# A change to a kernel

A Trainium2 kernel in Tile for eight cores. Each change is traced through the code before it is run; then its result is given, and at the end why.

## The inputs

From the reference program:

~~~python
kernel_name = 'mk_flamingo_gated_d1_seqx_r8_330a80'
~~~

The reference program's inputs, by name, type and shape, before any split over the cores:

~~~text
x: bfloat16 [8, 128, 128]
ctx_1024: bfloat16 [8, 128, 128]
g_xattn: bfloat16 [1]
g_ffn: bfloat16 [1]
L0_xattn_Wq: bfloat16 [128, 128]
L0_xattn_Wk: bfloat16 [128, 128]
L0_xattn_Wv: bfloat16 [128, 128]
L0_xattn_Wo: bfloat16 [128, 128]
L0_ffn_ln_gamma: bfloat16 [128]
L0_ffn_ln_beta: bfloat16 [128]
L0_ffn_router_w: bfloat16 [8, 128]
L0_ffn_gate_up_w: bfloat16 [8, 768, 128]
L0_ffn_down_w: bfloat16 [8, 128, 384]
L0_ffn_shared_gate_up_w: bfloat16 [256, 128]
L0_ffn_shared_down_w: bfloat16 [128, 128]
~~~

## The kernel

This version passes the check below.

~~~python
import concourse.bass as bass
import concourse.tile as tile
from concourse import mybir
from concourse.libnrt import (
    PhysicalAddress,
    get_dma_mask_from_physical,
    logical_to_physical_core_id,
)
F32 = mybir.dt.float32
F32R = mybir.dt.float32r
BF16 = mybir.dt.bfloat16
U32 = mybir.dt.uint32
ACT = mybir.ActivationFunctionType
ALU = mybir.AluOpType
AX = mybir.AxisListType
B = 8
S = 128
D = 128
E = 8
EPS = 1e-5
NEG = -1e9
SCALE = 8 ** -0.5
FOLD = float((1.0 + EPS) ** -0.5)
def input_shard_spec():
    return {
        "x": (("core_a", "core_b", "hbm"), None, None),
        "ctx_1024": (("core_a", "core_b", "hbm"), None, None),
    }
def kernel(tc: tile.TileContext, ins: dict, outs: list) -> None:
    nc = tc.nc
    out = outs[0]
    s, g, sp = nc.scalar, nc.gpsimd, nc.sync
    with tc.sbuf_pool(name="cst", bufs=1) as cst, tc.psum_pool(name="ps", bufs=1) as ps:
        def bank(tag, shape, dt, name):
            return ps.tile(shape, dt, name=name, tag=tag)
        def sb(shape, dt, name):
            return cst.tile(shape, dt, name=name)
        near = sb([96, 512], BF16, "near")
        far = sb([128, 512], BF16, "far")
        mine = sb([128, 128], BF16, "mine")
        with tc.manual_schedule():
            _compute(tc, ins, nc, bank, sb, mine)
        arrived = [tc.alloc_semaphore("arrived_near"), tc.alloc_semaphore("arrived_far")]
        gathered = [tc.alloc_semaphore("gathered_near"), tc.alloc_semaphore("gathered_far")]
        sent = tc.alloc_semaphore("sent")
        with tc.tile_critical(done={(gathered[0], 1): [near], (gathered[1], 1): [far, mine]}):
            for arm in g.switch_core_id(n=128):
                rank = arm.logical % 8
                root = PhysicalAddress.from_phys(
                    logical_to_physical_core_id(arm.logical - rank, arm.node_id_4), arm.pa.node_id)
                total = [0, 0]
                for r in range(1, 8):
                    src = PhysicalAddress.from_phys(
                        logical_to_physical_core_id(arm.logical - rank + r, arm.node_id_4), arm.pa.node_id)
                    m = get_dma_mask_from_physical(src.phys, root.phys)
                    half, slot = (0, near[32 * r - 32:32 * r, :]) if r < 4 else (1, far[32 * r - 128:32 * r - 96, :])
                    total[half] += 4 * m.bit_count()
                    if r == rank:
                        for a in range(4):
                            g.remote_dma(
                                slot[:, 128 * a:128 * a + 128], mine[32 * a:32 * a + 32, :],
                                remote_sem=arrived[half], local_sem=sent,
                                pid=root.pnc, routing_id=root.rid, dma_engine_mask=m)
                        g.memset(near[:].bitcast(F32), 0.0).then_inc(gathered[0], 1)
                        g.memset(far[:].bitcast(F32), 0.0).then_inc(gathered[1], 1)
                        g.wait_ge(sent, 4 * m.bit_count())
                if rank == 0:
                    g.wait_ge(arrived[0], total[0])
                    g.nop().then_inc(gathered[0], 1)
                    g.wait_ge(arrived[1], total[1])
                    g.nop().then_inc(gathered[1], 1)
        s.dma_start(out=out[0].rearrange("(p a) d -> a p d", a=4), in_=mine[:])
        sp.dma_start(out=out[1:4].rearrange("r (p a) d -> (r p) (a d)", a=4), in_=near[:])
        sp.dma_start(out=out[4:8].rearrange("r (p a) d -> (r p) (a d)", a=4), in_=far[:])
def _compute(tc, ins, nc, bank, sb, mine):
    v, s, g, pe, sp = nc.vector, nc.scalar, nc.gpsimd, nc.tensor, nc.sync
    x_sb = sb([128, 128], BF16, "x_sb")
    ctx_sb = sb([128, 128], BF16, "ctx_sb")
    wq = sb([128, 128], BF16, "wq")
    wk_ = sb([128, 128], BF16, "wk_")
    wv = sb([128, 128], BF16, "wv")
    wo = sb([128, 128], BF16, "wo")
    rw = sb([8, 128], BF16, "rw")
    vecs = sb([128, 4], BF16, "vecs")
    gb = sb([128, 128], BF16, "gb")
    brow = sb([1, 128], BF16, "brow")
    sp.dma_start(out=x_sb[:], in_=ins["x"][0])
    s.dma_start(out=ctx_sb[:], in_=ins["ctx_1024"][0])
    s.preload_act_table_set("natural_log_exp_and_others")
    s.dma_start(out=rw[:], in_=ins["L0_ffn_router_w"][:, :])
    sp.dma_start(out=wk_[:], in_=ins["L0_xattn_Wk"][:, :])
    sp.dma_start(out=wv[:], in_=ins["L0_xattn_Wv"][:, :])
    with nc.allow_non_contiguous_dma(reason="per-partition vectors"):
        sp.dma_start(out=vecs[:, 0:1], in_=ins["L0_ffn_ln_gamma"][:].unsqueeze(1))
    dif = sb([128, 128], F32, "dif")
    g.iota(dif[:], pattern=[[1, 128]], base=0, channel_multiplier=-1, allow_small_or_imprecise_dtypes=True)
    g.dma_start(out=wq[:], in_=ins["L0_xattn_Wq"][:, :])
    with nc.allow_non_contiguous_dma(reason="per-partition vectors"):
        g.dma_start(out=vecs[:, 2:3], in_=ins["g_xattn"][:].partition_broadcast(128))
        g.dma_start(out=vecs[:, 3:4], in_=ins["g_ffn"][:].partition_broadcast(128))
        g.dma_start(out=wo[:], in_=ins["L0_xattn_Wo"][:, :])
        g.dma_start(out=vecs[:, 1:2], in_=ins["L0_ffn_ln_beta"][:].unsqueeze(1))
        g.dma_start(out=gb[:], in_=ins["L0_ffn_ln_gamma"][:].partition_broadcast(128))
        g.dma_start(out=brow[:], in_=ins["L0_ffn_ln_beta"][:].unsqueeze(0))
    guT = sb([128, 1, 6144], BF16, "guT")
    sguT = sb([128, 1, 256], BF16, "sguT")
    dnT = sb([128, 3, 1024], BF16, "dnT")
    sdnT = sb([128, 1, 128], BF16, "sdnT")
    gu = ins["L0_ffn_gate_up_w"][:, :, :].rearrange("e f d -> (e f) d")
    dn = ins["L0_ffn_down_w"][:, :, :].rearrange("e d f -> (e d) f")
    for kind, i in (("h", 0), ("g", 0), ("d", 0), ("g", 1), ("g", 2), ("g", 3), ("s", 0), ("d", 1)):
        if kind == "g":
            sp.dma_start_transpose(out=guT[:, :, 1536 * i:1536 * i + 1536], in_=gu[1536 * i:1536 * i + 1536, :])
        elif kind == "d":
            sp.dma_start_transpose(out=dnT[:, :, 512 * i:512 * i + 512], in_=dn[512 * i:512 * i + 512, :])
        elif kind == "h":
            sp.dma_start_transpose(out=sguT[:], in_=ins["L0_ffn_shared_gate_up_w"][:, :])
        else:
            sp.dma_start_transpose(out=sdnT[:], in_=ins["L0_ffn_shared_down_w"][:, :])
    epst = sb([128, 1], F32, "epst")
    ident = sb([128, 128], BF16, "ident")
    neg_ident = sb([128, 128], BF16, "neg_ident")
    perm = sb([128, 128], BF16, "perm")
    mask_qk = sb([128, 128], BF16, "mask_qk")
    mask_kq = sb([128, 128], BF16, "mask_kq")
    sel = sb([128, 4], F32, "sel")
    vf = sb([128, 4, 4, 8], F32, "vf")
    vxp = sb([128, 2, 4, 160], BF16, "vxp")
    ones_e = sb([128, 4, 32], BF16, "ones_e")
    mean_c = sb([128, 1], BF16, "mean_c")
    ones_r = sb([1, 128], BF16, "ones_r")
    oner = sb([1, 128], F32, "oner")
    epsr = sb([1, 1], F32, "epsr")
    identr = sb([128, 128], F32R, "identr")
    gbf = sb([128, 128], F32, "gbf")
    xw = sb([128, 144], F32R, "xw")
    v.memset(epst[:], EPS)
    v.memset(mean_c[:], 1.0 / 128)
    v.memset(ones_r[:], 1.0)
    v.memset(oner[:], 1.0)
    v.memset(epsr[:], EPS * EPS / (1.0 + EPS))
    dif_p = dif[:].rearrange("k (p a) -> k a p", a=4)
    v.tensor_scalar(
        out=perm[:].rearrange("k (a p) -> k a p", a=4), in0=dif_p, scalar1=0.0, scalar2=None, op0=ALU.is_equal)
    v.tensor_scalar(out=mask_qk[:], in0=dif[:], scalar1=0.0, scalar2=NEG, op0=ALU.is_gt, op1=ALU.mult)
    v.tensor_scalar(out=ident[:], in0=dif[:], scalar1=0.0, scalar2=None, op0=ALU.is_equal)
    v.tensor_scalar(
        out=mask_kq[:].rearrange("k (a p) -> k a p", a=4), in0=dif_p, scalar1=0.0, scalar2=NEG,
        op0=ALU.is_lt, op1=ALU.mult)
    v.tensor_scalar(out=neg_ident[:], in0=ident[:], scalar1=-1.0, scalar2=None, op0=ALU.mult)
    v.tensor_scalar(out=xw[:, 0:128], in0=ident[:], scalar1=-1.0 / 128, scalar2=None, op0=ALU.add)
    v.tensor_reduce(
        out=sel[:].unsqueeze(2), in_=ident[:].rearrange("p (g j c) -> p j g c", g=4, j=4),
        axis=AX.XY, op=ALU.max)
    v.memset(ones_e[:], 0.0)
    for b in range(4):
        v.memset(ones_e[:, b, 8 * b:8 * b + 8], 1.0)
    v.memset(vxp[:, :, :, 0:128], 0.0)
    io = sb([128, 8], F32, "io")
    g.iota(io[:], pattern=[[1, 8]], base=0, channel_multiplier=0, allow_small_or_imprecise_dtypes=True)
    g.tensor_copy(out=identr[:], in_=ident[:])
    g.remote_dma_hostgen_rebase()
    sps = []
    for gi in range(4):
        t = bank(f"A{gi}", [128, 4, 128], F32, f"sps{gi}")
        pe.matmul(t[:], lhsT=perm[:], rhs=mask_qk[:].unsqueeze(1).to_broadcast([128, 4, 128]), start=True, stop=False)
        sps.append(t)
    stp = {}
    ST_BANK = {0: "B0", 1: "B2", 2: "B3", 3: "B1"}
    def st_bank(gi):
        stp[gi] = bank(ST_BANK[gi], [128, 4, 128], F32, f"stp{gi}")
    def st_mask(gi, j0=0, j1=4):
        pe.matmul(
            stp[gi][:, j0:j1, :], lhsT=ident[:],
            rhs=mask_kq[:].unsqueeze(1).to_broadcast([128, j1 - j0, 128]), start=j0 == 0, stop=False)
    def keep_warm(t, n):
        for _ in range(n):
            pe.matmul(t[:, 0, :], lhsT=ident[:], rhs=mask_qk[:], start=True, stop=True)
    pcw = bank("B0", [128, 2, 128], BF16, "pcw")
    pwq = bank("B1", [128, 128], BF16, "pwq")
    pxn = bank("B2", [128, 128], F32, "pxn")
    pk = bank("B3", [128, 4, 128], F32, "pk")
    st = sb([128, 6], F32, "st")
    mv = sb([128, 2], F32, "mv")
    rstd = sb([128, 1], F32, "rstd")
    xn = sb([128, 128], BF16, "xn")
    cT = sb([128, 2, 128], BF16, "cT")
    wqT = sb([128, 128], BF16, "wqT")
    wvT = sb([128, 128], BF16, "wvT")
    wo_p = sb([128, 128], F32R, "wo_p")
    ow = sb([128, 392], F32R, "ow")
    vecf = sb([128, 2], F32, "vecf")
    rwT = sb([128, 8], F32R, "rwT")
    rwTg = sb([128, 8], F32R, "rwTg")
    betb = sb([128, 128], F32R, "betb")
    xnT = sb([128, 128], BF16, "xnT")
    kx = sb([128, 4, 128], BF16, "kx")
    qT = sb([128, 128], BF16, "qT")
    tg = sb([128, 2], F32, "tg")
    v.bn_stats(out=st[:], in_=x_sb[:])
    v.bn_aggr(out=mv[:], in_=st[:])
    s.activation(out=rstd[:], in_=mv[:, 1:2], func=ACT.Ln, bias=epst[:])
    s.activation(out=rstd[:], in_=rstd[:], func=ACT.Exp, scale=-0.5)
    v.tensor_scalar(out=xn[:], in0=x_sb[:], scalar1=mv[:, 0:1], scalar2=rstd[:], op0=ALU.subtract, op1=ALU.mult)
    pe.transpose(pcw[:, 0, :], ctx_sb[:], ident[:])
    keep_warm(pk, 1)
    pe.transpose(pcw[:, 1, :], wk_[:], ident[:])
    s.copy(out=cT[:], in_=pcw[:])
    keep_warm(pk, 1)
    pe.transpose(pwq[:], wq[:], ident[:])
    s.copy(out=wqT[:], in_=pwq[:])
    keep_warm(pk, 2)
    prw = bank("B0", [128, 8], F32, "prw")
    pe.matmul(prw[:], lhsT=rw[:], rhs=ident[0:8, 0:8], start=True, stop=True)
    s.copy(out=rwT[:], in_=prw[:])
    pe.matmul(pxn[:], lhsT=xn[:], rhs=perm[:], start=True, stop=True)
    pe.matmul(pk[:, 0, :], lhsT=cT[:, 1, :], rhs=cT[:, 0, :], start=True, stop=True)
    s.copy(out=xnT[:], in_=pxn[:])
    v.tensor_tensor(
        out=kx[:],
        in0=pk[:, 0, :].unsqueeze(1).to_broadcast([128, 4, 128]),
        in1=sel[:].unsqueeze(2).to_broadcast([128, 4, 128]),
        op=ALU.mult,
    )
    pwv = bank("B1", [128, 128], BF16, "pwv")
    pe.transpose(pwv[:], wv[:], ident[:])
    s.copy(out=wvT[:], in_=pwv[:])
    st_bank(0)
    st_mask(0, 0, 3)
    pq = bank("B2", [128, 128], F32, "pq")
    pe.matmul(pq[:], lhsT=wqT[:], rhs=xnT[:], start=True, stop=True)
    st_mask(0, 3, 4)
    st_bank(3)
    st_mask(3, 0, 3)
    s.activation(out=tg[:], in_=vecs[:, 2:4], func=ACT.Exp, scale=2.0)
    s.copy(out=qT[:], in_=pq[:])
    v.tensor_scalar(out=tg[:], in0=tg[:], scalar1=1.0, scalar2=None, op0=ALU.add)
    v.reciprocal(out=tg[:], in_=tg[:])
    v.tensor_scalar(out=tg[:], in0=tg[:], scalar1=-2.0, scalar2=1.0, op0=ALU.mult, op1=ALU.add)
    v.tensor_scalar(
        out=wo_p[:].rearrange("p (j g c) -> p j g c", g=4, j=4),
        in0=wo[:].rearrange("p (g j c) -> p j g c", g=4, j=4), scalar1=tg[:, 0:1], scalar2=None, op0=ALU.mult)
    pv_ = bank("B3", [128, 128], F32, "pv_")
    pe.matmul(pv_[:], lhsT=cT[:, 0, :], rhs=wvT[:], start=True, stop=True)
    s.copy(out=vf[:], in_=pv_[:].rearrange("p (g j c) -> p j g c", g=4, j=4))
    vhi = vxp[:, 0].rearrange("p j (g c) -> p j g c", c=40)[:, :, :, 0:8]
    vlo = vxp[:, 1].rearrange("p j (g c) -> p j g c", c=40)[:, :, :, 0:8]
    g.tensor_copy(out=vecf[:], in_=vecs[:, 0:2])
    g.tensor_scalar(out=vecf[:, 0:1], in0=vecf[:, 0:1], scalar1=FOLD, scalar2=None, op0=ALU.mult)
    g.tensor_tensor(out=rwTg[:], in0=rwT[:], in1=vecf[:, 0:1].to_broadcast([128, 8]), op=ALU.mult)
    g.tensor_copy(out=betb[:], in_=vecf[:, 1:2].to_broadcast([128, 128]))
    g.tensor_copy(out=vhi, in_=vf[:])
    g.tensor_tensor(out=vlo, in0=vf[:], in1=vhi, op=ALU.subtract)
    mrow = sb([128, 16], BF16, "mrow")
    pT = sb([128, 16, 128], BF16, "pT")
    for gi in range(4):
        r = slice(32 * gi, 32 * gi + 32)
        pe.matmul(sps[gi][:], lhsT=qT[r, :], rhs=kx[r], start=False, stop=True, tile_position=(32 * gi, 0))
    st_mask(3, 3, 4)
    st_bank(1)
    st_mask(1)
    st_bank(2)
    st_mask(2)
    for j in range(4):
        for gi in range(4):
            r = slice(32 * gi, 32 * gi + 32)
            pe.matmul(
                stp[gi][:, j, :], lhsT=kx[r, j, :], rhs=qT[r, :], start=False, stop=False,
                tile_position=(32 * gi, 0))
    HALVES = {gi: [(0, 4)] for gi in range(4)}
    for gi in range(4):
        for j0, j1 in HALVES[gi]:
            v.tensor_reduce(
                out=mrow[:, 4 * gi + j0:4 * gi + j1], in_=sps[gi][:, j0:j1, :], axis=AX.X, op=ALU.max)
    def sub_max_pe(gi, j0=0, j1=4):
        for j in range(j0, j1):
            h = 4 * gi + j
            pe.matmul(
                stp[gi][:, j, :], lhsT=mrow[:, h:h + 1].to_broadcast([128, 128]), rhs=neg_ident[:],
                start=False, stop=j == 3)
    def sub_max_act(gi, j0=0, j1=4):
        s.activation(
            out=pT[:, 4 * gi + j0:4 * gi + j1, :], in_=stp[gi][:, j0:j1, :], func=ACT.Exp, scale=SCALE)
    def sub_max(gi):
        for half in HALVES[gi]:
            sub_max_pe(gi, *half)
            sub_max_act(gi, *half)
    den = bank("A1", [128, 128], F32, "den")
    num = bank("A2", [128, 128], F32, "num")
    acc = bank("A3", [128, 128], F32, "acc")
    def pv(gi):
        for part in range(3):
            for j in range(4):
                r = slice(32 * j, 32 * j + 32)
                p = pT[:, 4 * gi + j, :]
                if part == 0:
                    pe.matmul(
                        den[r, :], lhsT=ones_e[:, gi, :], rhs=p, start=gi == 0, stop=gi == 3,
                        tile_position=(0, 32 * j))
                else:
                    pe.matmul(
                        num[r, :], lhsT=vxp[:, part - 1, j, 32 * gi:32 * gi + 32], rhs=p,
                        start=gi == 0 and part == 1, stop=gi == 3 and part == 2, tile_position=(0, 32 * j))
    htg = sb([128, 2], F32, "htg")
    sub_max_pe(0)
    pwc = bank("A0", [128, 16], F32, "pwc")
    pe.matmul(pwc[:, 0:8], lhsT=xw[:, 0:128], rhs=rwTg[:], start=True, stop=True)
    pe.matmul(pwc[:, 8:16], lhsT=betb[:], rhs=rwT[:], start=True, stop=True)
    sub_max_act(0)
    s.copy(out=xw[:, 128:144], in_=pwc[:])
    g.tensor_scalar(out=htg[:], in0=tg[:, 1:2].to_broadcast([128, 2]), scalar1=0.5, scalar2=None, op0=ALU.mult)
    g.tensor_scalar(out=gbf[:], in0=gb[:], scalar1=FOLD, scalar2=None, op0=ALU.mult)
    sub_max(1)
    sub_max(2)
    pwo = bank("A0", [128, 392], F32, "pwo")
    pe.matmul(pwo[:, 0:136], lhsT=wo_p[:], rhs=xw[:, 0:136], start=True, stop=True)
    pe.matmul(pwo[:, 136:264], lhsT=x_sb[:], rhs=perm[:], start=True, stop=True)
    pe.matmul(pwo[:, 264:392], lhsT=wo_p[:], rhs=identr[:], start=True, stop=True)
    sub_max(3)
    pv(0)
    pv(1)
    pv(2)
    s.copy(out=ow[:, 0:264], in_=pwo[:, 0:264])
    warm = bank("B0", [128, 4, 128], F32, "warm")
    pv(3)
    x1T = bank("B2", [128, 128], F32, "x1T")
    x1 = bank("B1", [128, 136], F32, "x1")
    pe.matmul(acc[:], lhsT=perm[:], rhs=x_sb[:], start=True, stop=False)
    pe.matmul(x1T[:], lhsT=xw[:, 0:128], rhs=ow[:, 136:264], start=True, stop=False)
    pe.matmul(x1[:], lhsT=ow[:, 136:264], rhs=xw[:, 0:136], start=True, stop=False)
    keep_warm(warm, 5)
    oT = sb([128, 128], F32R, "oT")
    lden = sb([128, 128], F32, "lden")
    rden = sb([128, 128], F32, "rden")
    s.activation(out=lden[:], in_=den[:], func=ACT.Ln)
    s.activation(out=rden[:], in_=lden[:], func=ACT.Exp, scale=-1.0)
    v.tensor_tensor(out=oT[:], in0=num[:], in1=rden[:], op=ALU.mult)
    s.copy(out=ow[:, 264:392], in_=pwo[:, 264:392])
    sq = sb([128, 128], BF16, "sq")
    rs = sb([128, 1], F32, "rs")
    xg = sb([128, 128], BF16, "xg")
    drs = sb([128, 128], BF16, "drs")
    lg = sb([128, 8], F32, "lg")
    mx = sb([128, 8], F32, "mx")
    nT = sb([128, 128], BF16, "nT")
    sdnS = sb([128, 128], BF16, "sdnS")
    var = bank("A1", [128, 1], F32, "var")
    pn = bank("A2", [128, 128], F32, "pn")
    pe.matmul(var[:], lhsT=oner[:], rhs=epsr[:], start=True, stop=False)
    keep_warm(warm, 2)
    pe.matmul(x1T[:], lhsT=ow[:, 0:128], rhs=oT[:], start=False, stop=True)
    s.activation(out=sq[:], in_=x1T[:], func=ACT.Square)
    pe.matmul(x1[:], lhsT=oT[:], rhs=ow[:, 0:136], start=False, stop=True)
    v.tensor_tensor(out=xg[:], in0=x1[:, 0:128], in1=gbf[:], op=ALU.mult)
    pe.matmul(acc[:], lhsT=oT[:], rhs=ow[:, 264:392], start=False, stop=False)
    pe.matmul(pn[:], lhsT=brow[:], rhs=ones_r[:], start=True, stop=False)
    pe.matmul(var[:], lhsT=sq[:], rhs=mean_c[:], start=False, stop=True)
    s.activation(out=rs[:], in_=var[:], func=ACT.Ln)
    s.activation(out=rs[:], in_=rs[:], func=ACT.Exp, scale=-0.5)
    s.preload_act_table_set("silu_and_others")
    keep_warm(warm, 12)
    v.tensor_scalar(out=drs[:], in0=ident[:], scalar1=rs[:], scalar2=None, op0=ALU.mult)
    pe.matmul(pn[:], lhsT=xg[:], rhs=drs[:], start=False, stop=True)
    v.scalar_tensor_tensor(
        out=lg[:], in0=x1[:, 128:136], scalar=rs[:], in1=xw[:, 136:144], op0=ALU.mult, op1=ALU.add)
    v.max(out=mx[:], in_=lg[:])
    v.tensor_copy(out=nT[:], in_=pn[:])
    order = [(e, b) for e in range(6) for b in range(3)] + [(8, 0)] + [(e, b) for e in (6, 7) for b in range(3)]
    steps, at = [], 0
    for n in (2, 4, 4, 4, 4, 4, 3):
        steps.append(order[at:at + n])
        at += n
    last = {e: max(i for i, st_ in enumerate(steps) for x in st_ if x[0] == e) for e in range(9)}
    ypa = bank("A1", [128, 4, 128], F32, "ypa")
    ypb = bank("A2", [128, 4, 128], F32, "ypb")
    gps, ups, hs, sgs, ybf = {}, {}, {}, {}, {}
    dc = sb([128, 6, 128], BF16, "dc")
    comb = sb([128, 8], F32, "comb")
    def proj(i, half):
        if i >= len(steps):
            return
        n = len(steps[i])
        tag = ("B2", "B1", "A0")[i % 3] if half == 0 else ("B3", "B0", "B3", "B0", "B3", "B0", "B1")[i]
        t = bank(tag, [128, n, 128], F32, f"gu{half}_{i}")
        for k, (e, b) in enumerate(steps[i]):
            if e == 8:
                w = sguT[:, 0, 128 * half:128 * half + 128]
            else:
                c0 = e * 768 + half * 384 + b * 128
                w = guT[:, 0, c0:c0 + 128]
            pe.matmul(t[:, k, :], lhsT=w, rhs=nT[:], start=True, stop=True)
        (ups if half else gps)[i] = t
    def silu(i):
        if i >= len(steps):
            return
        sgs[i] = sb([128, len(steps[i]), 128], F32, f"sg{i}")
        s.activation(out=sgs[i][:], in_=gps[i][:], func=ACT.Silu)
    def hmul(i):
        hs[i] = sb([128, len(steps[i]), 128], BF16, f"h{i}")
        v.tensor_tensor(out=hs[i][:], in0=ups[i][:], in1=sgs[i][:], op=ALU.mult)
    yps = {}
    SLOT = {0: (0, 0), 1: (0, 1), 2: (1, 0), 3: (1, 1), 4: (0, 2), 5: (2, 0), 6: (1, 2), 7: (0, 3)}
    def yslot(e):
        b, k = SLOT[e]
        return (ypa, ypb, yps.get(5))[b][:, k, :]
    def down(i):
        for k, (e, b) in enumerate(steps[i]):
            if e == 8:
                pe.matmul(acc[:], lhsT=hs[i][:, k, :], rhs=sdnS[:], start=False, stop=False)
            else:
                pe.matmul(
                    yslot(e), lhsT=hs[i][:, k, :], rhs=dnT[:, b, e * 128:e * 128 + 128], start=b == 0, stop=b == 2)
    def yevac(e, n=2):
        b, k = SLOT[e]
        t = sb([128, n, 128], BF16, f"y{e}")
        s.copy(out=t[:], in_=(ypa, ypb, yps.get(5))[b][:, k:k + n, :])
        for i in range(n):
            ybf[e + i] = t[:, i, :]
    def accum(e, stop=False):
        pe.matmul(acc[:], lhsT=dc[:, e, :], rhs=ybf[e], start=False, stop=stop)
    proj(0, 0)
    proj(0, 1)
    proj(1, 0)
    proj(1, 1)
    ix = sb([128, 8], U32, "ix")
    nb = sb([128, 1], F32, "nb")
    th = sb([128, 8], F32, "th")
    dn_ = sb([128, 8], F32, "dn_")
    ex = sb([128, 8], F32, "ex")
    zs = sb([128, 1], F32, "zs")
    cc = sb([128, 1], F32, "cc")
    u = sb([128, 1], F32, "u")
    ixf = sb([128, 2], F32, "ixf")
    ca = sb([128, 8], F32, "ca")
    cb = sb([128, 8], F32, "cb")
    ms = sb([128, 8], F32, "ms")
    md = sb([128, 8], F32, "md")
    v.tensor_scalar(out=nb[:], in0=mx[:, 0:1], scalar1=-0.5, scalar2=None, op0=ALU.mult)
    v.max_index(out=ix[:], in_max=mx[:], in_values=lg[:])
    s.activation(out=th[:], in_=mx[:], func=ACT.Tanh, scale=0.5, bias=nb[:])
    silu(0)
    v.tensor_scalar(out=dn_[:], in0=th[:], scalar1=-1.0, scalar2=1.0, op0=ALU.mult, op1=ALU.add)
    v.reciprocal(out=dn_[:], in_=dn_[:])
    proj(2, 0)
    silu(1)
    g.tensor_copy(out=ixf[:], in_=ix[:, 0:2])
    g.tensor_scalar(out=ca[:], in0=io[:], scalar1=ixf[:, 0:1], scalar2=htg[:, 0:1], op0=ALU.is_equal, op1=ALU.mult)
    g.tensor_scalar(out=cb[:], in0=io[:], scalar1=ixf[:, 1:2], scalar2=htg[:, 0:1], op0=ALU.is_equal, op1=ALU.mult)
    g.tensor_tensor(out=ms[:], in0=ca[:], in1=cb[:], op=ALU.add)
    g.tensor_tensor(out=md[:], in0=ca[:], in1=cb[:], op=ALU.subtract)
    hmul(0)
    v.scalar_tensor_tensor(out=ex[:], in0=th[:], scalar=1.0, in1=dn_[:], op0=ALU.add, op1=ALU.mult, accum_out=zs[:])
    proj(3, 0)
    proj(2, 1)
    silu(2)
    hmul(1)
    down(0)
    proj(4, 0)
    silu(3)
    v.tensor_scalar(out=cc[:], in0=ex[:, 1:2], scalar1=-0.5, scalar2=0.5, op0=ALU.mult, op1=ALU.add)
    v.reciprocal(out=zs[:], in_=zs[:])
    proj(5, 0)
    proj(3, 1)
    down(1)
    hmul(2)
    s.activation(out=u[:], in_=cc[:], func=ACT.Tanh, scale=zs[:])
    silu(4)
    v.scalar_tensor_tensor(out=comb[:], in0=md[:], scalar=u[:], in1=ms[:], op0=ALU.mult, op1=ALU.add)
    g.tensor_tensor(out=sdnS[:], in0=sdnT[:, 0, :], in1=tg[:, 1:2].to_broadcast([128, 128]), op=ALU.mult)
    for e in range(0, 6, 2):
        g.tensor_tensor(
            out=dc[:, e:e + 2, :], in0=ident[:].unsqueeze(1).to_broadcast([128, 2, 128]),
            in1=comb[:, e:e + 2].unsqueeze(2).to_broadcast([128, 2, 128]), op=ALU.mult)
    hmul(3)
    yevac(0)
    proj(4, 1)
    down(2)
    silu(5)
    proj(6, 0)
    proj(5, 1)
    hmul(4)
    proj(6, 1)
    down(3)
    silu(6)
    hmul(5)
    yevac(2)
    yps[5] = bank("A0", [128, 1, 128], F32, "yp5")
    accum(0)
    accum(1)
    down(4)
    hmul(6)
    yevac(4, 1)
    yevac(5, 1)
    accum(2)
    accum(3)
    down(5)
    accum(4)
    accum(5, stop=True)
    prev = sb([128, 128], F32, "prev")
    part = sb([128, 128], F32, "part")
    s.copy(out=prev[:], in_=acc[:])
    down(6)
    v.scalar_tensor_tensor(out=part[:], in0=yslot(6), scalar=comb[:, 6:7], in1=prev[:], op0=ALU.mult, op1=ALU.add)
    v.scalar_tensor_tensor(out=mine[:], in0=yslot(7), scalar=comb[:, 7:8], in1=part[:], op0=ALU.mult, op1=ALU.add)
~~~

## The check

Each version is built for the chip and then run in the instruction-level simulator with its race detector on. The run must end, and the outputs must be finite and agree with the reference within bounds. A version can fail by a data race, a semaphore race, a deadlock, NaN or inf, wrong values, a read of memory that it has not written, or a refusal by the build. The simulator fills memory that was never written with NaN and refuses most reads of bytes that still belong to an earlier tile. Tile gives a tile its slot at its first write; tiles of one tag take their slots in the order in which the code first writes them, while other ready work may be reordered; a deadlock over slots is found when the kernel is built.

## Change 1, to the kernel above

~~~diff
--- before.py
+++ after.py
@@ -124,6 +124,7 @@
     mask_qk = sb([128, 128], BF16, "mask_qk")
     mask_kq = sb([128, 128], BF16, "mask_kq")
     sel = sb([128, 4], F32, "sel")
+    one_ = sb([128, 1], F32, "one_")
     vf = sb([128, 4, 4, 8], F32, "vf")
     vxp = sb([128, 2, 4, 160], BF16, "vxp")
     ones_e = sb([128, 4, 32], BF16, "ones_e")
@@ -137,6 +138,7 @@
     v.memset(epst[:], EPS)
     v.memset(mean_c[:], 1.0 / 128)
     v.memset(ones_r[:], 1.0)
+    v.memset(one_[:], 1.0)
     v.memset(oner[:], 1.0)
     v.memset(epsr[:], EPS * EPS / (1.0 + EPS))
     dif_p = dif[:].rearrange("k (p a) -> k a p", a=4)
@@ -374,8 +376,10 @@
     ypa = bank("A1", [128, 4, 128], F32, "ypa")
     ypb = bank("A2", [128, 4, 128], F32, "ypb")
     gps, ups, hs, sgs, ybf = {}, {}, {}, {}, {}
-    dc = sb([128, 6, 128], BF16, "dc")
-    comb = sb([128, 8], F32, "comb")
+    comb = sb([128, 6], F32, "comb")
+    comw = sb([128, 2], BF16, "comw")
+    cbb = sb([128, 2, 128], BF16, "cbb")
+    nTw = sb([128, 2, 128], BF16, "nTw")
     def proj(i, half):
         if i >= len(steps):
             return
@@ -388,7 +392,8 @@
             else:
                 c0 = e * 768 + half * 384 + b * 128
                 w = guT[:, 0, c0:c0 + 128]
-            pe.matmul(t[:, k, :], lhsT=w, rhs=nT[:], start=True, stop=True)
+            rhs = nTw[:, e - 6, :] if half and e in (6, 7) else nT[:]
+            pe.matmul(t[:, k, :], lhsT=w, rhs=rhs, start=True, stop=True)
         (ups if half else gps)[i] = t
     def silu(i):
         if i >= len(steps):
@@ -399,25 +404,24 @@
         hs[i] = sb([128, len(steps[i]), 128], BF16, f"h{i}")
         v.tensor_tensor(out=hs[i][:], in0=ups[i][:], in1=sgs[i][:], op=ALU.mult)
     yps = {}
-    SLOT = {0: (0, 0), 1: (0, 1), 2: (1, 0), 3: (1, 1), 4: (0, 2), 5: (2, 0), 6: (1, 2), 7: (0, 3)}
+    SLOT = {0: (0, 0), 1: (0, 1), 2: (1, 0), 3: (1, 1), 4: (0, 2), 5: (2, 0)}
     def yslot(e):
         b, k = SLOT[e]
         return (ypa, ypb, yps.get(5))[b][:, k, :]
-    def down(i):
+    def down(i, stop=False):
+        n = len(steps[i])
         for k, (e, b) in enumerate(steps[i]):
-            if e == 8:
-                pe.matmul(acc[:], lhsT=hs[i][:, k, :], rhs=sdnS[:], start=False, stop=False)
+            if e >= 6:
+                w = sdnS[:] if e == 8 else dnT[:, b, e * 128:e * 128 + 128]
+                pe.matmul(acc[:], lhsT=hs[i][:, k, :], rhs=w, start=False, stop=stop and k == n - 1)
             else:
                 pe.matmul(
                     yslot(e), lhsT=hs[i][:, k, :], rhs=dnT[:, b, e * 128:e * 128 + 128], start=b == 0, stop=b == 2)
-    def yevac(e, n=2):
-        b, k = SLOT[e]
-        t = sb([128, n, 128], BF16, f"y{e}")
-        s.copy(out=t[:], in_=(ypa, ypb, yps.get(5))[b][:, k:k + n, :])
-        for i in range(n):
-            ybf[e + i] = t[:, i, :]
-    def accum(e, stop=False):
-        pe.matmul(acc[:], lhsT=dc[:, e, :], rhs=ybf[e], start=False, stop=stop)
+    def yevac(e):
+        ybf[e] = sb([128, 128], BF16, f"y{e}")
+        s.activation(out=ybf[e][:], in_=yslot(e), func=ACT.Copy, scale=comb[:, e:e + 1])
+    def accum(e):
+        pe.matmul(acc[:], lhsT=ident[:], rhs=ybf[e][:], start=False, stop=False)
     proj(0, 0)
     proj(0, 1)
     proj(1, 0)
@@ -428,7 +432,7 @@
     dn_ = sb([128, 8], F32, "dn_")
     ex = sb([128, 8], F32, "ex")
     zs = sb([128, 1], F32, "zs")
-    cc = sb([128, 1], F32, "cc")
+    w = sb([128, 1], F32, "w")
     u = sb([128, 1], F32, "u")
     ixf = sb([128, 2], F32, "ixf")
     ca = sb([128, 8], F32, "ca")
@@ -450,32 +454,36 @@
     g.tensor_tensor(out=md[:], in0=ca[:], in1=cb[:], op=ALU.subtract)
     hmul(0)
     v.scalar_tensor_tensor(out=ex[:], in0=th[:], scalar=1.0, in1=dn_[:], op0=ALU.add, op1=ALU.mult, accum_out=zs[:])
+    g.tensor_tensor(out=w[:], in0=ex[:, 1:2], in1=one_[:], op=ALU.subtract)
+    g.tensor_tensor(out=w[:], in0=w[:], in1=zs[:], op=ALU.divide)
     proj(3, 0)
     proj(2, 1)
     silu(2)
     hmul(1)
     down(0)
     proj(4, 0)
+    s.activation(out=u[:], in_=w[:], func=ACT.Tanh, scale=-0.5)
     silu(3)
-    v.tensor_scalar(out=cc[:], in0=ex[:, 1:2], scalar1=-0.5, scalar2=0.5, op0=ALU.mult, op1=ALU.add)
-    v.reciprocal(out=zs[:], in_=zs[:])
+    v.scalar_tensor_tensor(
+        out=comw[:], in0=md[:, 6:8], scalar=u[:], in1=ms[:, 6:8], op0=ALU.mult, op1=ALU.add)
     proj(5, 0)
+    pcb = bank("B2", [128, 2, 128], F32, "pcb")
+    for e in range(2):
+        pe.matmul(pcb[:, e, :], lhsT=comw[:, e:e + 1].to_broadcast([128, 128]), rhs=ident[:], start=True, stop=True)
     proj(3, 1)
     down(1)
+    s.copy(out=cbb[:], in_=pcb[:])
+    g.tensor_tensor(out=sdnS[:], in0=sdnT[:, 0, :], in1=tg[:, 1:2].to_broadcast([128, 128]), op=ALU.mult)
+    g.tensor_tensor(out=nTw[:], in0=nT[:].unsqueeze(1).to_broadcast([128, 2, 128]), in1=cbb[:], op=ALU.mult)
+    g.scalar_tensor_tensor(out=comb[:], in0=md[:, 0:6], scalar=u[:], in1=ms[:, 0:6], op0=ALU.mult, op1=ALU.add)
     hmul(2)
-    s.activation(out=u[:], in_=cc[:], func=ACT.Tanh, scale=zs[:])
     silu(4)
-    v.scalar_tensor_tensor(out=comb[:], in0=md[:], scalar=u[:], in1=ms[:], op0=ALU.mult, op1=ALU.add)
-    g.tensor_tensor(out=sdnS[:], in0=sdnT[:, 0, :], in1=tg[:, 1:2].to_broadcast([128, 128]), op=ALU.mult)
-    for e in range(0, 6, 2):
-        g.tensor_tensor(
-            out=dc[:, e:e + 2, :], in0=ident[:].unsqueeze(1).to_broadcast([128, 2, 128]),
-            in1=comb[:, e:e + 2].unsqueeze(2).to_broadcast([128, 2, 128]), op=ALU.mult)
     hmul(3)
-    yevac(0)
     proj(4, 1)
     down(2)
     silu(5)
+    yevac(0)
+    yevac(1)
     proj(6, 0)
     proj(5, 1)
     hmul(4)
@@ -484,21 +492,18 @@
     silu(6)
     hmul(5)
     yevac(2)
+    yevac(3)
     yps[5] = bank("A0", [128, 1, 128], F32, "yp5")
     accum(0)
     accum(1)
     down(4)
     hmul(6)
-    yevac(4, 1)
-    yevac(5, 1)
+    yevac(4)
+    yevac(5)
     accum(2)
     accum(3)
     down(5)
     accum(4)
-    accum(5, stop=True)
-    prev = sb([128, 128], F32, "prev")
-    part = sb([128, 128], F32, "part")
-    s.copy(out=prev[:], in_=acc[:])
-    down(6)
-    v.scalar_tensor_tensor(out=part[:], in0=yslot(6), scalar=comb[:, 6:7], in1=prev[:], op0=ALU.mult, op1=ALU.add)
-    v.scalar_tensor_tensor(out=mine[:], in0=yslot(7), scalar=comb[:, 7:8], in1=part[:], op0=ALU.mult, op1=ALU.add)
+    accum(5)
+    down(6, stop=True)
+    s.copy(out=mine[:], in_=acc[:])
~~~

### Trace

1. The diff, hunk by hunk.
- Adds `one_` [128,1] F32 and `v.memset(one_[:], 1.0)`.
- Drops `dc`, narrows `comb` to six columns, and adds `comw` [128,2], `cbb` and `nTw` [128,2,128], all BF16.
- `proj` takes `nTw[:, e - 6, :]` as rhs for half 1 of experts 6 and 7.
- `SLOT` loses 6 and 7, and `down` sends e >= 6 into `acc` (A3).
- `yevac` evacuates one expert with `scale=comb[:, e:e + 1]`, and `accum` uses `ident`.
- `cc` becomes `w`, computed by two GpSimd ops, and the Tanh for `u` moves before `silu(3)`.
- `comw` is written on `v`. A new bank `pcb` takes tag B2 and is copied to `cbb`. `sdnS`, `nTw` and `comb` are written on `g`.
- The tail `prev`/`part`/`mine` becomes `down(6, stop=True)` and `s.copy(out=mine[:], in_=acc[:])`.

2. Steps by hand. `order` has 18 + 1 + 6 = 25 entries, cut 2,4,4,4,4,4,3. Step 0 is e0 b0-1. Step 1 is e0 b2, e1 b0-2. Step 2 is e2 b0-2, e3 b0. Step 3 is e3 b1-2, e4 b0-1. Step 4 is e4 b2, e5 b0-2. Step 5 is (8,0), e6 b0-2. Step 6 is e7 b0-2. So `nTw` is first read in `proj(5, 1)` and then in `proj(6, 1)`. The write `g.tensor_tensor(out=nTw[:]...` stands before both in the code, so Tile records a true dependency.

3. Is the gate arithmetic the same? The old argument was (0.5 - 0.5·ex1)·(1/zs). The new one is `w` = (ex1 - 1)/zs, then Tanh with `scale=-0.5`, which gives -0.5(ex1 - 1)/zs. They are equal. The removed `v.reciprocal(out=zs...)` had no other reader, and the divide now reads the raw sum from `accum_out=zs[:]`. `one_` is written by the early memset. The formula holds.

4. Does `cbb` hold the right orientation? `pcb[m,n]` = sum over k of comw[k,e]·ident[k,n] = comw[n,e], the same on every partition m. `nT` is [feature, token], so `nTw` scales each token's column by its weight. The up projection is linear, and h = silu(gate)·up then carries the weight once, because the gate half keeps `nT`. Thus down of e6 and e7 can go straight into `acc`. Tokens are permuted alike in `x1`, `lg`, `nT` and `acc`, and `ident` keeps that order. The additional BF16 roundings are of the size already accepted for `dc` and `ybf`.

5. Are experts 0 to 5 weighted once? `yevac` multiplies row token by `comb[:, e]`, with tokens on partitions, and `accum` adds it through `ident`. `comb` columns 0:6 come from `md[:, 0:6]`, `u` and `ms[:, 0:6]`; the highest index read is 5. `ybf[e][:]` is a tile now, and no reader of the old list form is left. Weighting is single.

6. B2 slots. The writers in order are gps0 (`proj(0,0)`), gps3, `pcb`, gps6. `pcb`'s first write needs `silu(3)` done with gps3. `silu(3)` follows the Tanh of `u` on ScalarE. That Tanh needs `w`, thus `ex` and `zs`, written after `hmul(0)`, which needs `silu(0)` and `proj(0,1)`. All stand earlier. `pcb` also needs `comw`, which follows `hmul(1)` on VectorE; `hmul(1)` needs `silu(1)` and `proj(1,1)`, which precede. gps6 waits for `s.copy(out=cbb[:]...`, which comes before `silu(4)`. No cycle.

7. The other tags. `proj(5,0)` takes A0 after `silu(2)`; `proj(3,1)` takes B0 after `hmul(1)`; `proj(4,1)` takes B3 after `hmul(2)`; `proj(5,1)` takes B0 after `hmul(3)`; `proj(6,1)` takes B1 after `silu(4)`. `hmul(3)` needs `proj(3,1)`, which stands after `pcb` on TensorE, but `comw` stands before `hmul(2)` on VectorE, so that wait runs forward. `yps[5]` takes A0 after `silu(5)`. Each wait points to an earlier line.

8. ScalarE's `yevac(0)` waits for `comb`, behind `nTw` on GpSimd, which waits for `cbb`, an earlier ScalarE line. TensorE's `down(3)` writes e4 into `ypa` after the reads by `yevac(0)` and `yevac(1)`, both written earlier. ScalarE before that needs `proj(5,0)`, `proj(4,0)` and `pcb`, which stand earlier on TensorE. This closes as well.

9. PSUM bits. The Trainium skill's PSUM page says `first_mm` clears bits over the whole bank, not data. In A1, e0 ends before e1 starts and e4 starts after both; in A2, e2 ends before e3 starts. The two `pcb` groups run one after the other, and nothing is accumulated across them. `acc` had its only `start=True` at `perm`·`x_sb`, and A3 takes no other group afterwards, so the new e6 and e7 matmuls add. `stop` falls on k = 2 of step 6, after `down(5)` and all `accum` calls.

10. Same-bank meetings of ScalarE and TensorE: `yevac(2)` reads A2 after `down(3)`; `yevac(4)` reads A1 after `down(4)`; `s.copy(mine)` reads A3 after `down(6)`. Tile serializes same-bank pairs, so no collision follows.

11. Operand legality. No GpSimd operand is PSUM: `ex`, `one_`, `zs`, `cbb`, `nT`, `md`, `ms`, `u` are all SBUF, and `pcb` leaves through ScalarE. The stride-0 `comw` lhsT has the form used for `mrow`. The per-partition scale is a pointer operand that ScalarE takes. Open is whether the builder accepts `ALU.divide` in a GpSimd `tensor_tensor` and `scalar_tensor_tensor` on GpSimd; the Trainium skill does not say, and no printed line refuses them.

12. GpSimd neighbours: `w` is written and then read by the next Pool instruction on the same partitions, and each core owns its 16 partitions, with Tile adding any wait. The two ops each read [128,1] columns, so the in-place `w` is elementwise. `sdnS` moves earlier and still reads `sdnT` and `tg`, both written before; its reader is `down(5)`.

13. `mine` is now written by ScalarE before the critical section that reads it; the closing `done` list is untouched, so Tile's dependency holds for the new writer.

14. Weighing: no order, slot, index or value fault was found. The riskiest new access is the read of `nTw` in `proj(5, 1)`, closed by the earlier GpSimd write that depends on `cbb`. The residual doubt is a build refusal of the two GpSimd operations. The forecast is a pass.

Verdict before the run: it passes the check (chance of passing: 70 in 100).

### Result

The version was refused by the build.

~~~text
AssertionError: tensor_tensor on nc.gpsimd: divide with in0 dt.float32, in1 dt.float32 and out dt.float32 has no Pool-engine datapath: with a floating-point out the Pool engine runs only pow, or add, subtract and mult on floating-point inputs (neuron-cc: NCC_IBIR766 "the Pool engine only supports pow/add/subtract/mult for float TensorTensor", or NCC_IXCG966 / NCC_IXCG083 when in0 is a 32- or 64-bit integer); use nc.vector.tensor_tensor
~~~

## Trying a fix

Step 11 left this open. The message refuses a `tensor_tensor` on `nc.gpsimd` with `divide` and float32 in0, in1 and out: for a floating-point out the Pool engine has only pow, add, subtract and mult. The added line that divides `w` by `zs` is that instruction; the subtract above it is allowed. The repair must supply (ex1 - 1)/zs from allowed operations. `v.reciprocal` in place on `zs`, the form of the passing kernel, makes the divide a multiply that stays on GpSimd; no other line reads `zs`. The only GpSimd `scalar_tensor_tensor` writes `comb`. The message does not name it, but no passing line shows it on that engine, so a refusal there is possible; a mult and an add replace it on GpSimd.

~~~diff
--- before.py
+++ after.py
@@ -456,5 +456,6 @@
     v.scalar_tensor_tensor(out=ex[:], in0=th[:], scalar=1.0, in1=dn_[:], op0=ALU.add, op1=ALU.mult, accum_out=zs[:])
     g.tensor_tensor(out=w[:], in0=ex[:, 1:2], in1=one_[:], op=ALU.subtract)
-    g.tensor_tensor(out=w[:], in0=w[:], in1=zs[:], op=ALU.divide)
+    v.reciprocal(out=zs[:], in_=zs[:])
+    g.tensor_tensor(out=w[:], in0=w[:], in1=zs[:], op=ALU.mult)
     proj(3, 0)
     proj(2, 1)
@@ -476,5 +477,6 @@
     g.tensor_tensor(out=sdnS[:], in0=sdnT[:, 0, :], in1=tg[:, 1:2].to_broadcast([128, 128]), op=ALU.mult)
     g.tensor_tensor(out=nTw[:], in0=nT[:].unsqueeze(1).to_broadcast([128, 2, 128]), in1=cbb[:], op=ALU.mult)
-    g.scalar_tensor_tensor(out=comb[:], in0=md[:, 0:6], scalar=u[:], in1=ms[:, 0:6], op0=ALU.mult, op1=ALU.add)
+    g.tensor_tensor(out=comb[:], in0=md[:, 0:6], in1=u[:].to_broadcast([128, 6]), op=ALU.mult)
+    g.tensor_tensor(out=comb[:], in0=comb[:], in1=ms[:, 0:6], op=ALU.add)
     hmul(2)
     silu(4)
~~~

Every GpSimd `tensor_tensor` is now an add, a subtract or a mult. The reciprocal stands after the sum in `zs` and before `hmul(1)`, so no wait runs backward, and `comb` is updated elementwise on the same partitions. No tile or bank is added. What remains is a second fault hidden by the refusal, such as the error from `comw`, `cbb` and `nTw` in BF16. That doubt is small, so a pass is likely. Chance of passing: 86 in 100.

The patched version passed the check.

The pass confirms that the version builds and agrees with the reference once the divide is gone and `comb` is rewritten; the patched version was not run on a chip. The patch cures the fault for the check. It gives up computing the quotient wholly on GpSimd, since the second write of `w` now waits for a VectorE reciprocal. The rewrite of `comb` was not tested alone, so its need is not proven. No other GpSimd divide stands in the code.

## Why change 1 failed

The rule that decides the case comes from the message: it is a list of the operations that the Pool engine runs in a `tensor_tensor` with a floating-point output. The build applies it to each such instruction, so no order of events matters. Before the change, VectorE took the reciprocal of `zs` and ScalarE applied it as the Tanh's `scale`, so no GpSimd instruction divided.

On a chip. The build refuses this version, so no program exists and nothing reaches a chip.

The trace in hindsight. Step 11 raised the right doubt but did not close it: it named both GpSimd forms and left the question there. The misjudgement is in step 14, which kept the build refusal only as a residual doubt and forecast a pass.

The printed code gave a warning. Every `reciprocal` instruction in the kernel before the change is on VectorE, as in `v.reciprocal(out=zs[:], in_=zs[:])`, and its GpSimd `tensor_tensor` lines use only add, subtract and mult. The change moved a division to an engine on which the kernel had never done one. The message gives the exact list of operations.

Step 3 checked the arithmetic of the divide correctly but not the engine. In step 11, "No GpSimd operand is PSUM" is true and settles only memory. Step 2 says that `nTw` is first read in `proj(5, 1)`, which holds: step 5 of `steps` contains e6. The PSUM and slot findings agree with the patched version, which keeps those lines and passes.

To carry over. When a change moves arithmetic to GpSimd, check each ALU operation with its dtypes against what that engine accepts: a `tensor_tensor` there with a floating-point output takes only pow, or add, subtract and mult on floating-point inputs. A division moved from VectorE is an open build risk until a rule closes it.
